# A change to a kernel

A Trainium2 kernel in raw Bass. Each change is traced through the code before it is run; then its result is given, and at the end why.

## The inputs

From the reference program:

~~~python
kernel_name = 'mk_prb_d1_jaxref_r8_603534'
_drawn_inputs = setup_inputs
def setup_inputs(seed: int=0):
    np.random.seed(seed)
    _w = jnp.asarray
    def _L0_attn_setup():
        import jax, jax.numpy as jnp
        import numpy as np
        N_HEAD = 16
        MIN_CTX = 32
        FULL_CTX = 128
        def _pruning_ratio(T):
            if T < MIN_CTX:
                return 1.0
            if T >= FULL_CTX:
                return 0.2
            progress = (T - MIN_CTX) / (FULL_CTX - MIN_CTX)
            return 0.5 - 0.3 * progress
        key = jax.random.key(seed)
        ks = jax.random.split(key, 3)
        B, T, C = (2, 256, 128)
        x = jax.random.normal(ks[0], (B, T, C), jnp.float32)
        w_attn = jax.random.normal(ks[1], (3 * C, C), jnp.float32) * 0.02
        b_attn = jnp.zeros((3 * C,), jnp.float32)
        w_proj = jax.random.normal(ks[2], (C, C), jnp.float32) * 0.02
        b_proj = jnp.zeros((C,), jnp.float32)
        return {'x': x, 'w_attn': w_attn, 'b_attn': b_attn, 'w_proj': w_proj, 'b_proj': b_proj}
    _L0_attn_in = _L0_attn_setup()
    def _L0_ffn_setup():
        import jax, jax.numpy as jnp
        import numpy as np
        B, S, D_MODEL, D_FF, E, R, TOP_K = (4, 256, 128, 512, 8, 16, 2)
        key = jax.random.key(seed)
        ks = jax.random.split(key, 9)
        sd = 1.0 / np.sqrt(D_MODEL)
        return {'hidden_states': jax.random.normal(ks[0], (B, S, D_MODEL), jnp.float32), 'wi': jax.random.normal(ks[1], (D_FF, D_MODEL), jnp.float32) * sd, 'bi': jax.random.normal(ks[2], (D_FF,), jnp.float32) * 0.01, 'wo': jax.random.normal(ks[3], (D_MODEL, D_FF), jnp.float32) * (1.0 / np.sqrt(D_FF)), 'bo': jax.random.normal(ks[4], (D_MODEL,), jnp.float32) * 0.01, 'lora_A': jax.random.normal(ks[5], (E, R, D_MODEL), jnp.float32) * sd, 'lora_B': jax.random.normal(ks[6], (E, D_FF, R), jnp.float32) * 0.02, 'gate_w': jax.random.normal(ks[7], (E, D_MODEL), jnp.float32) * sd, 'gate_b': jax.random.normal(ks[8], (E,), jnp.float32) * 0.01}
    _L0_ffn_in = _L0_ffn_setup()
    _d = {'L0_attn_x': _L0_attn_in['x'], 'L0_attn_w_attn': _L0_attn_in['w_attn'], 'L0_attn_b_attn': _L0_attn_in['b_attn'], 'L0_attn_w_proj': _L0_attn_in['w_proj'], 'L0_attn_b_proj': _L0_attn_in['b_proj'], 'L0_ffn_wi': _L0_ffn_in['wi'], 'L0_ffn_bi': _L0_ffn_in['bi'], 'L0_ffn_wo': _L0_ffn_in['wo'], 'L0_ffn_bo': _L0_ffn_in['bo'], 'L0_ffn_lora_A': _L0_ffn_in['lora_A'], 'L0_ffn_lora_B': _L0_ffn_in['lora_B'], 'L0_ffn_gate_w': _L0_ffn_in['gate_w'], 'L0_ffn_gate_b': _L0_ffn_in['gate_b']}
    _x0 = _d['L0_attn_x']
    _d['L0_attn_x'] = jax.random.normal(jax.random.fold_in(jax.random.key(seed), 1), (8, 512, 128), dtype=_x0.dtype)
    del _x0
    return _d
def setup_inputs(seed=0):
    import zlib
    import numpy as np
    out = dict(_drawn_inputs(seed))
    spreads = {'L0_attn_b_attn': (0.0, 0.531), 'L0_attn_b_proj': (0.0, 0.1)}
    factors = {'L0_attn_w_attn': 8.0,
     'L0_attn_w_proj': 3.586,
     'L0_ffn_bi': 8.0,
     'L0_ffn_bo': 6.371,
     'L0_ffn_gate_b': 23.412}
    for name, (base, spread) in spreads.items():
        noise = np.random.default_rng([zlib.crc32(name.encode()), seed]).standard_normal(out[name].shape)
        drawn = base * np.exp(spread * noise) if base else spread * noise
        out[name] = jnp.asarray(drawn.astype(out[name].dtype))
    for name, factor in factors.items():
        out[name] = (out[name] * factor).astype(out[name].dtype)
    return out
~~~

## The kernel

This version passes the check below. Parts that the changes do not touch are left out, as marked.

~~~python
from contextlib import ExitStack
import concourse.bass as bass
from concourse import mybir
F32 = mybir.dt.float32
BF16 = mybir.dt.bfloat16
ALU = mybir.AluOpType
ACT = mybir.ActivationFunctionType
# ... lines 8 to 13 stand in the diff
NF = FF // P
KEEP = max(1, int(T * 0.2)) - 1
SCALE = 1.0 / HD ** 0.5
EPS = 1e-5
BIG = 1.0e30
MARK = -3.0e38
FAST = 2
SLACK = 8 * FAST
HALVINGS = 8
REACH = 1.25
AIM = KEEP - SLACK / 2 + 0.5
PADS = SLACK
ROUNDS = -(-KEEP // 8)
WIDE = PADS + T
VW = HD + 1
# ... lines 29 to 31 left out
ROWS = 96
UNITS = [(a, h, 4 // w) for a, w in ((0, 1), (1, 2), (2, 4), (3, 4)) for h in range(0, NH, 4 // w)]
NU = len(UNITS)
LAST = [max(u for u in range(NU) if UNITS[u][0] == a) for a in range(NA)]
HEADS_TO = [sum(x[2] for x in UNITS[:u + 1]) for u in range(NU)]
OFF = [P * a * (a + 1) // 2 for a in range(NA + 1)]
FOFF = [sum(T - P * x for x in range(c)) for c in range(NA + 1)]
NS_RING, NT_RING, NM_RING = 3, 2, 2
# ... lines 40 to 55 stand in the diff
        jobs = [(-1, (name, 0), "act") for name in SETUP_JOBS] if setup else []
# ... lines 57 to 63 stand in the diff
        for i, (t, key, who) in enumerate(jobs):
            self.at.setdefault(t, []).append(key)
# ... lines 66 to 74 left out
def build(nc, x, w_attn, b_attn, w_proj, b_proj, wi, bi, wo, bo, lora_a, lora_b, gate_w, gate_b, out):
    ctx = ExitStack()
    with ctx:
# ... lines 78 to 82 left out
        ident16 = sb("ident16", [P, P], BF16)
        ones = sb("ones", [P, T])
        later = sb("later", [P, 2, T])
        causal = sb("causal", [P, P])
        minus_half = sb("minus_half", [P, NA])
# ... lines 88 to 107 left out
        wi_t = sb("wi_t", [C, FF])
        wo_t = sb("wo_t", [P, NF, C])
        b_t = sb("b_t", [NE * R, FF])
        a_t = sb("a_t", [C, NE * R])
# ... lines 112 to 116 left out
        xs = sb("xs", [P, 2, NA, C])
        stats = sb("stats", [P, NA, 6])
        mv = sb("mv", [P, NA, 2])
        var = sb("var", [P, NA])
        rstd = sb("rstd", [P, NA])
        xn = sb("xn", [P, NA, C])
        xnt = sb("xnt", [C, 2, T])
        qk32 = sb("qk32", [P, 2, T])
        parts = sb("parts", [P, 2, 3, T], BF16)
        qs = sb("qs", [ROWS, 2, NH, T], BF16)
        ks = sb("ks", [ROWS, 2, NH, T], BF16)
        va = sb("va", [P, 2, NA, NH * VW])
        s0 = sb("s0", [P, FOFF[NA]])
        ft = sb("ft", [P, FOFF[NA]])
        nf = sb("nf", [P, OFF[NA]])
        work = sb("work", [P, NA, WIDE])
        junk = sb("junk", [P, 2, T], BF16)
        greatest = sb("greatest", [P, NA])
        halves = sb("halves", [P, HALVINGS, NA])
        cut = sb("cut", [P, NA])
        above = sb("above", [P, NA])
# ... lines 138 to 140 left out
        flag = sb("flag", [1, 1])
# ... lines 142 to 148 left out
        top8 = sb("top8", [P, NA, 8])
        mask = sb("mask", [P, 2, OFF[NA]])
        logit = sb("logit", [P, NA, NE])
        less = sb("less", [P, NA, NE + 1])
        expd = sb("expd", [P, NA, NE + 1])
        eq = sb("eq", [P, NA, NE])
        tie = sb("tie", [P, NA, NE])
        hot = sb("hot", [P, 2, NA, NE])
        best = sb("best", [P, 4, NA])
        den = sb("den", [P, NA])
        vsum = sb("vsum", [P, 2, NA])
        rest = sb("rest", [P, 2, T])
        hot_x = sb("hot_x", [P, 2, 2, NA, NE * R], BF16)
# ... lines 162 to 165 left out
        down = sb("down", [P, NA, C])
# ... lines 167 to 174 left out
        ps_s = [bank(f"ps_s{i}") for i in range(NS_RING)]
# ... lines 176 to 184 left out
        w_in, x_in, const, w_prep = s["w_in"], s["x_in"], s["const"], s["w_prep"]
        scored, masked, shifted, turned = s["scored"], s["masked"], s["shifted"], s["turned"]
        weighed, summed, normed = s["weighed"], s["summed"], s["normed"]
        m_full, act_read, dve_read = s["m_full"], s["act_read"], s["dve_read"]
        varred, rooted, xn_done, split, stacked = s["varred"], s["rooted"], s["xn_done"], s["split"], s["stacked"]
        less_done, exp_done, hot_done, hot_wide = s["less_done"], s["exp_done"], s["hot_done"], s["hot_wide"]
        scanned, nf_done, selected, mask_done = s["scanned"], s["nf_done"], s["selected"], s["mask_done"]
        h_sum, stored = s["h_sum"], s["stored"]
        dve_chain, pool_chain, act_chain, sel = s["dve_chain"], s["pool_chain"], s["act_chain"], s["sel"]
        zeroed, halved, counted, rested, parted = s["zeroed"], s["halved"], s["counted"], s["rested"], s["parted"]
        again = s["again"]
        x_d = x.rearrange("b (a p) c -> b p a c", p=P)
# ... lines 197 to 204 stand in the diff
                eng.wait_ge(m_full, full(name, k))
            def wait_read(eng, name, k):
                who, n = plan.reads[name, k]
                eng.wait_ge(act_read if who == "act" else dve_read, n)
            def m_bank(name, k):
                return ps_m[plan.place[name, k] % NM_RING]
            with nc.Block() as block:
# ... lines 212 to 218 stand in the diff
                def _(sp):
                    if setup:
                        sp.dma_start(xs[:, 0, :, :], x_d[0]).then_inc(x_in, 16)
                        sp.dma_start(raw_attn, w_attn.rearrange("(t p) c -> p t c", p=P)).then_inc(w_in, 16)
                        sp.dma_start(raw_wi, wi.rearrange("(f p) c -> p f c", p=P)).then_inc(w_in, 16)
                        sp.dma_start(raw_wo, wo).then_inc(w_in, 16)
# ... lines 225 to 227 left out
                        sp.dma_start(raw_a, lora_a.rearrange("e r c -> (e r) c")).then_inc(w_in, 16)
                        sp.dma_start(raw_wp, w_proj).then_inc(w_in, 16)
                        sp.dma_start(raw_gate[:, :], gate_w).then_inc(w_in, 16)
                        sp.dma_start(raw_bi[:, :], bi.rearrange("(f p) -> f p", p=P)).then_inc(w_in, 16)
                        sp.dma_start(raw_bqk[:, :], b_attn[0:2 * P].rearrange("(t p) -> t p", p=P)).then_inc(w_in, 16)
                        sp.dma_start(bias_row[:, 0:P], b_attn[2 * P:3 * P].rearrange("(o p) -> o p", o=1))\
                            .then_inc(w_in, 16)
# ... lines 235 to 250 stand in the diff
                                sp.wait_ge(split, 2 * k + t + 1)
                                stack, part = ((qs, Q_PART), (ks, K_PART))[t]
                                for j in range(len(part)):
                                    sp.dma_start(stack[8 * j:8 * j + 8, into(k), :, :], parts[:, t, part[j], :])\
# ... lines 255 to 260 stand in the diff
                        store(sp, steps - 1, 1)
                        sp.wait_ge(stored, 32 * steps)
                    sp.wait_ge(stacked, 192 * preps)
                @block.gpsimd
                def _(pool):
                    chain = [0]
                    def link(ins):
                        chain[0] += 1
                        ins.then_inc(pool_chain, 1)
                        pool.wait_ge(pool_chain, chain[0])
                    if setup:
# ... lines 272 to 279 left out
                        for j in range(2):
                            link(nc.gpsimd.affine_select(out=later[:, j, :], in_=later[:, j, :], compare_op=ALU.is_gt,
                                                         fill=0.0, base=0, pattern=[[1, T]], channel_multiplier=-1))
                        link(nc.gpsimd.affine_select(out=later[:, 0, :], in_=later[:, 0, :], compare_op=ALU.is_gt,
                                                     fill=0.0, base=0, pattern=[[0, T]], channel_multiplier=1))
                        link(nc.gpsimd.memset(causal[:, :], 0.0))
                        link(nc.gpsimd.affine_select(out=causal[:, :], in_=causal[:, :], compare_op=ALU.is_ge,
                                                     fill=-BIG, base=0, pattern=[[-1, P]], channel_multiplier=1))
                        link(nc.gpsimd.iota(query[:, :], pattern=[[P, NA]], base=1, channel_multiplier=1,
                                            allow_small_or_imprecise_dtypes=True))
# ... lines 290 to 295 stand in the diff
                            a, h0, g = UNITS[o]
                            w = P * (a + 1)
                            for j in range(g):
                                col = ar[:, t % NA_RING, w * j:w * j + w]
# ... lines 300 to 336 stand in the diff
                                    wait_read(pool, f"h{f}1", k)
                                    if f == 0 and k >= 1:
                                        wait_full(pool, "down", k - 1)
                                    nc.gpsimd.tensor_tensor(hsum[:, f, :], h[:, 2 * (f % 2), :], h[:, 2 * (f % 2) + 1, :],
                                                            ALU.add).then_inc(h_sum, 1)
                @block.scalar
                def _(act):
                    chain = [0]
                    def link(ins):
                        chain[0] += 1
                        ins.then_inc(act_chain, 1)
# ... lines 348 to 350 left out
                    if setup:
# ... lines 352 to 370 left out
                        copy(bqk_col[:, 0:1], m[:, 268:269], "small", 0, False, scale=SCALE)
# ... lines 372 to 377 stand in the diff
                            if plan.reads[name, n][0] != "act":
# ... lines 379 to 412 left out
                        if 0 <= u < NU * steps:
                            a, h0, g = UNITS[u % NU]
                            act.wait_ge(turned, u + 1)
                            if u >= NP_RING:
                                act.wait_ge(summed, u - NP_RING + 1)
# ... lines 418 to 446 stand in the diff
                        i_place = plan.place[name, n]
                        if i_place >= NM_RING:
                            wait_read(pe, *plan.last[i_place - NM_RING])
# ... lines 450 to 498 left out
                        elif name == "flag":
                            pe.wait_ge(sel, n + 1)
                            last = nc.tensor.matmul(m[0:1, 0:NA], ones[:, 0:1], bad[:, 0, :], start=True, stop=True)
                        elif name[0] == "f":
                            a = int(name[1])
                            pe.wait_ge(scanned, NA * (n + 1))
                            for j in range(a + 1):
# ... lines 506 to 522 stand in the diff
                                                    skip_group_check=(j == 1))
                        elif name == "down":
# ... lines 525 to 543 left out
                        last.then_inc(m_full, 1)
                    def score(u):
                        k, o = divmod(u, NU)
                        a, h0, g = UNITS[o]
                        w = P * (a + 1)
                        if o == 0 and k >= 1:
                            pe.wait_ge(stacked, 192 * k)
                        if u >= NS_RING:
# ... lines 552 to 559 stand in the diff
                        a, h0, g = UNITS[o]
                        pe.wait_ge(shifted, NH * NA * k + HEADS_TO[o])
                        if u >= NT_RING:
                            pe.wait_ge(weighed, u - NT_RING + 1)
                        for j in range(g * (a + 1)):
                            last = nc.tensor.transpose(ps_t[u % NT_RING][:, P * j:P * j + P],
                                                       ar[:, u % NA_RING, P * j:P * j + P], ident[:, :])
                        last.then_inc(turned, 1)
                    def weigh(u):
                        k, o = divmod(u, NU)
                        a, h0, g = UNITS[o]
                        pe.wait_ge(weighed, u + 1)
                        if h0 == 0 and NA * k + a >= 1:
                            pe.wait_ge(normed, NA * k + a)
                        for j in range(g):
                            hh = h0 + j
# ... lines 576 to 582 stand in the diff
                            fill(name, 0)
                    for t in range(end):
                        for name, n in plan.at.get(t, []):
                            fill(name, n)
# ... lines 587 to 593 left out
                def _(dve):
                    chain = [0]
                    def link(ins):
                        chain[0] += 1
                        ins.then_inc(dve_chain, 1)
                        dve.wait_ge(dve_chain, chain[0])
# ... lines 600 to 621 left out
                    def moments(n):
                        c = into(n)
                        dve.wait_ge(x_in, 16 * (n + 1))
                        for a in range(NA):
                            last = nc.vector.bn_stats(stats[:, a, :], xs[:, c, a, :])
                            last.then_inc(dve_chain, 1)
                            chain[0] += 1
                        dve.wait_ge(dve_chain, chain[0])
                        for a in range(NA):
                            nc.vector.bn_aggr(mv[:, a, :], stats[:, a, :]).then_inc(dve_chain, 1)
                            chain[0] += 1
                        dve.wait_ge(dve_chain, chain[0])
                        nc.vector.tensor_scalar(var[:, :], mv[:, :, 1], EPS, None, ALU.add).then_inc(varred, 1)
                    def normalise(n):
                        dve.wait_ge(rooted, n + 1)
                        if n >= 1:
                            wait_full(dve, "xt", n - 1)
                        for a in range(NA):
                            nc.vector.tensor_scalar(xn[:, a, :], xs[:, into(n), a, :], mv[:, a, 0:1], rstd[:, a:a + 1],
                                                    ALU.subtract, ALU.mult).then_inc(xn_done, 1)
# ... lines 642 to 670 left out
                    def share(n):
                        dve.wait_ge(exp_done, n + 1)
                        link(nc.vector.tensor_reduce(den[:, :], expd[:, :, 0:NE], AX, ALU.add))
                        link(nc.vector.reciprocal(den[:, :], den[:, :]))
                        c = into(n)
                        link(nc.vector.tensor_scalar(vsum[:, c, :], expd[:, :, NE:NE + 1].rearrange("p a o -> p (a o)"),
                                                     1.0, None, ALU.add))
                        link(nc.vector.tensor_tensor(vsum[:, c, :], vsum[:, c, :], den[:, :], ALU.mult))
# ... lines 679 to 694 left out
                    def search_start(n):
                        dve.wait_ge(dve_read, plan.reads[f"f{NA - 1}", n][1])
                        link(nc.vector.tensor_tensor(step_to[:, :], greatest[:, :], reach[:, :], ALU.mult))
                        for r in range(HALVINGS):
                            link(nc.vector.tensor_scalar(halves[:, r, :], step_to[:, :], 0.5 ** (r + 1), None, ALU.mult))
                        nc.vector.tensor_copy(cut[:, :], halves[:, 0, :]).then_inc(halved, 1)
                    def search_count(n, r):
# ... lines 702 to 706 left out
                        for a in (0, 1):
                            w = P * (a + 1)
                            chain[0] += 1
                            nc.vector.tensor_scalar(work[:, a, PADS:PADS + w], nf[:, OFF[a]:OFF[a + 1]], cut[:, a:a + 1],
                                                    None, ALU.is_lt, ALU.add, accum_out=above[:, a:a + 1])\
                                .then_inc(dve_chain, 1)
                    def search_step(n, r):
                        dve.wait_ge(dve_chain, chain[0])
                        dve.wait_ge(counted, 2 * HALVINGS * n + 2 * (r + 1))
                        link(nc.vector.tensor_tensor(step_to[:, :], above[:, :], few[:, :], ALU.is_ge))
# ... lines 717 to 723 stand in the diff
                        for a in range(NA):
                            chain[0] += 1
# ... lines 726 to 731 stand in the diff
                                                            in1=count[:, :], op0=ALU.mult, op1=ALU.add))
                        link(nc.vector.tensor_scalar(bad[:, 1, :], bad[:, 1, :], KEEP - SLACK - 0.5, None, ALU.is_lt))
                        nc.vector.tensor_tensor(bad[:, 0, :], bad[:, 0, :], bad[:, 1, :], ALU.add).then_inc(sel, 1)
                        link(nc.vector.tensor_scalar(count[:, :], count[:, :], SLACK - KEEP, None, ALU.add))
                        link(nc.vector.tensor_tensor(pads01[:, :, :], pad_no[:, :, :],
# ... lines 737 to 759 stand in the diff
                        dve.wait_ge(dve_read, plan.reads["flag", n][1])
                        link(nc.vector.tensor_copy(flag_i[:, :], flag[:, :]))
                        failed = dve.value_load(flag_i[0:1, 0:1])
                        with dve.If(failed > 0):
                            dve.sem_clear(again)
                            nc.vector.memset(work[:, :, 0:PADS], MARK).then_inc(again, 1)
                            dve.wait_ge(again, 1)
                            nc.vector.memset(work[:, :, 0:8 * ROUNDS - KEEP], 1.0e37).then_inc(again, 1)
# ... lines 768 to 780 left out
                    def penalties():
                        for a in range(NA):
                            data = work[:, a, PADS:PADS + P * (a + 1)]
                            nc.vector.tensor_scalar(data, data, MARK / 2, -BIG, ALU.is_gt, ALU.mult).then_inc(selected, 1)
                    for t in range(end):
                        k, o = divmod(t, NU)
                        for name, n in plan.at.get(t, []):
# ... lines 788 to 790 left out
                            if name == "v":
# ... lines 792 to 795 left out
                                elif n >= 1:
                                    dve.wait_ge(summed, NU * n)
# ... lines 798 to 803 left out
                            elif name == "gate":
                                route(n)
                            elif name[0] == "s":
# ... lines 807 to 813 stand in the diff
                                if n >= 1 and a == 0:
                                    dve.wait_ge(mask_done, NA * n)
                                nc.vector.tensor_scalar(nf[:, OFF[a]:OFF[a + 1]], m[:, 0:P * (a + 1)], -1.0, None,
                                                        ALU.mult, ALU.min, accum_out=greatest[:, a:a + 1])\
                                    .then_inc(dve_read, 1)
                            elif name[0:4] == "mask":
# ... lines 820 to 824 left out
                                nc.vector.tensor_tensor(zm[:, j, :], m[:, :], z[:, :], ALU.mult).then_inc(dve_read, 1)
                            elif name == "down":
# ... lines 827 to 834 stand in the diff
                                wait_full(dve, name, n)
                                wait_read(dve, "down", n)
# ... lines 837 to 842 left out
                        if k < steps:
                            a, h0, g = UNITS[o]
# ... lines 845 to 848 left out
                            if h0 == 0 and k >= 1:
                                dve.wait_ge(mask_done, NA * (k - 1) + a + 1)
# ... lines 851 to 857 stand in the diff
                                if t == NU * kk + LAST[a] + LAG_P:
                                    dve.wait_ge(summed, NU * kk + LAST[a] + 1)
                                    if kk >= 1:
                                        wait_full(dve, f"yt{a}", kk - 1)
                                    o3 = ps_o[:, 0:NH * VW].rearrange("p (h d) -> p h d", d=VW)
                                    link(nc.vector.reciprocal(rec[:, :].rearrange("p (h o) -> p h o", o=1),
                                                              o3[:, :, HD:VW]))
                                    nc.vector.tensor_tensor(
# ... lines 866 to 897 stand in the diff
    import numpy as _np
# ... lines 899 to 911 left out
~~~

## The check

Each version is built for the chip and then run in the instruction-level simulator with its race detector on. The run must end, and the outputs must be finite and agree with the reference within bounds. A version can fail by a data race, a semaphore race, a deadlock, NaN or inf, wrong values, a read of memory that it has not written, or a refusal by the build. The simulator fills memory that was never written with NaN and refuses most reads of bytes that still belong to an earlier tile.

## Change 1, to the kernel above

~~~diff
--- before.py
+++ after.py
@@ -8,6 +8,7 @@
 AX = mybir.AxisListType.X
 P = 128
 B, T, C = 8, 512, 128
+STEPS = 4
 NH, HD = 16, 8
 NA = T // P
 FF, NE, R = 512, 8, 16
@@ -40,16 +41,22 @@
 NA_RING, NP_RING = 6, 4
 LAG_T, LAG_P = 3, 6
 TAIL = 12
-HIDDEN_AT = (12, 19, 25, 31)
-FFN_JOBS = [("z", 1, "act"), ("mask0", 5, "dve"), ("mask1", 9, "dve")] + \
+HIDDEN_AT = (14, 18, 22, 26)
+FFN_JOBS = [("z", 1, "act"), ("mask0", 2, "dve"), ("mask1", 3, "dve")] + \
     [(f"h{f}{j}", HIDDEN_AT[f] + j, "act") for f in range(NF) for j in range(2)] + \
-    [("down", 37, "dve")]
+    [("down", 31, "dve")]
 ATT_JOBS = [(f"yt{a}", LAST[a] + LAG_P + 2, "act") for a in range(NA)] + \
     [("proj0", 39, "dve"), ("proj1", LAST[3] + LAG_P + 4, "dve")]
-PREP_JOBS = [("xt", 2, "act"), ("q", 3, "act"), ("k", 4, "act"), ("v", 7, "dve"), ("gate", 8, "dve")] + \
-    [(f"s{c}", 11 + c, "dve") for c in range(NA)] + [(f"f{a}", 15 + a, "dve") for a in range(NA)] + \
-    [("flag", 38, "dve")]
-SEARCH_AT = 20
+EARLY_JOBS = [("xt", 2, "act"), ("q", 3, "act"), ("k", 4, "act"), ("gate", 8, "dve")]
+LATE_JOBS = [(f"s{c}", c, "dve") for c in range(NA)] + [("v", 4, "dve")] + \
+    [(f"f{a}", 5 + a, "dve") for a in range(NA)] + [("flag", 31, "dve")]
+AHEAD = 10
+SEARCH_AT = 9
+MARK_AT = SEARCH_AT + 2 * HALVINGS
+def early_at(n):
+    return NU * n - AHEAD if n else 0
+def late_at(n):
+    return NU * n + 5 if n else 11
 SETUP_JOBS = ["w_attn", "w_in", "w_out", "lora_b", "small", "rows"]
 class Plan:
     def __init__(self, steps, preps, setup):
@@ -57,7 +64,8 @@
         for k in range(steps):
             jobs += [(NU * k + o, (name, k), who) for name, o, who in FFN_JOBS + ATT_JOBS]
         for n in range(preps):
-            jobs += [(NU * n + o, (name, n), who) for name, o, who in PREP_JOBS]
+            jobs += [(early_at(n) + o, (name, n), who) for name, o, who in EARLY_JOBS]
+            jobs += [(late_at(n) + o, (name, n), who) for name, o, who in LATE_JOBS]
         jobs.sort(key=lambda x: x[0])
         self.at, self.number, self.place, self.reads, self.last = {}, {}, {}, {}, []
         counts = {"act": 0, "dve": 0}
@@ -197,8 +205,12 @@
         out_d = out.rearrange("b (a p) c -> b p a c", p=P)
         def run_block(i, steps, preps, setup=False):
             plan = Plan(steps, preps, setup)
-            into = (lambda n: 0) if setup else (lambda n: 1 - n)
+            into = (lambda n: 0) if setup else (lambda n: (n + 1) % 2)
             end = NU * max(steps, preps) + (TAIL if steps else 0)
+            def early(t):
+                return [(n, t - early_at(n)) for n in range(preps) if t >= early_at(n)]
+            def late(t):
+                return [(n, t - late_at(n)) for n in range(preps) if t >= late_at(n)]
             def full(name, k):
                 return plan.number[name, k] + 1
             def wait_full(eng, name, k):
@@ -212,7 +224,7 @@
                 def store(sp, k, part):
                     wait_read(sp, ("proj0", "proj1")[part], k)
                     lo, hi = ((0, NA - 1), (NA - 1, NA))[part]
-                    b = i * 2 + k
+                    b = i * STEPS + k
                     sp.dma_start(out_d[bass.ds(b, 1), :, lo:hi, :].rearrange("o p a c -> p (o a) c"),
                                  res[:, lo:hi, :]).then_inc(stored, 16)
                 @block.sync
@@ -235,16 +247,20 @@
                         sp.dma_start(bias_row[:, P:P + NE], gate_b.rearrange("(o p) -> o p", o=1)).then_inc(w_in, 16)
                         sp.dma_start(bp_row[:, :], b_proj.rearrange("(o p) -> o p", o=1)).then_inc(w_in, 16)
                         sp.dma_start(bo_row[:, :], bo.rearrange("(o p) -> o p", o=1)).then_inc(w_in, 16)
+                    def fetch(n):
+                        if n >= 1:
+                            wait_read(sp, "down", n - 1)
+                        b = i * STEPS + (1 + n)
+                        if n == STEPS - 1:
+                            b = (B - STEPS) - i * (B - STEPS)
+                        sp.dma_start(xs[:, into(n), :, :],
+                                     x_d[bass.ds(b, 1)].rearrange("o p a c -> p (o a) c")).then_inc(x_in, 16)
+                    if not setup:
+                        fetch(0)
                     for k in range(max(steps, preps)):
                         if k < preps:
-                            if not setup:
-                                if k >= 1:
-                                    wait_read(sp, "down", k - 1)
-                                b = i * 2 + (1 + k)
-                                sp.dma_start(xs[:, into(k), :, :],
-                                             x_d[bass.ds(b, 1)].rearrange("o p a c -> p (o a) c")).then_inc(x_in, 16)
                             for t in range(2):
-                                if t == 0 and k >= 1 and not setup:
+                                if t == 0 and k >= 1:
                                     sp.wait_ge(scored, NU * k)
                                 if setup:
                                     sp.wait_ge(zeroed, 2)
@@ -255,6 +271,8 @@
                                         .then_inc(stacked, 16)
                         if k >= 1 and steps:
                             store(sp, k - 1, 1)
+                        if not setup and k + 1 < preps:
+                            fetch(k + 1)
                         if k < steps:
                             store(sp, k, 0)
                     if steps:
@@ -290,6 +308,39 @@
                         link(nc.gpsimd.iota(pad_no[:, :, :], pattern=[[0, NA], [1, PADS]], base=0, channel_multiplier=0,
                                             allow_small_or_imprecise_dtypes=True))
                         nc.gpsimd.memset(va[:, :, :, :], 1.0).then_inc(const, 1)
+                    def pool_early(n, e):
+                        if e == 0:
+                            pool.wait_ge(varred, n + 1)
+                            if setup:
+                                pool.wait_ge(pool_chain, chain[0])
+                            nc.gpsimd.tensor_tensor(rstd[:, :], var[:, :], minus_half[:, :], ALU.pow).then_inc(rooted, 1)
+                        if e in (4, 5):
+                            j = e - 4
+                            wait_read(pool, ("q", "k")[j], n)
+                            nc.gpsimd.tensor_tensor(rest[:, j, :], qk32[:, j, :], parts[:, j, 0, :], ALU.subtract)\
+                                .then_inc(rested, 1)
+                        if e in (6, 7):
+                            j = e - 6
+                            pool.wait_ge(parted, 2 * n + j + 1)
+                            nc.gpsimd.tensor_tensor(parts[:, j, 2, :], rest[:, j, :], parts[:, j, 1, :], ALU.subtract)\
+                                .then_inc(split, 1)
+                    def pool_late(n, e):
+                        if 5 <= e < 5 + NA:
+                            a = e - 5
+                            wait_read(pool, f"f{a}", n)
+                            edge = nf[:, OFF[a] + P * a:OFF[a + 1]]
+                            nc.gpsimd.tensor_tensor(edge, edge, causal[:, :], ALU.add).then_inc(nf_done, 1)
+                        if MARK_AT + 7 <= e < MARK_AT + 7 + NA:
+                            a = e - MARK_AT - 7
+                            pool.wait_ge(selected, NA * n + a + 1)
+                            edge = work[:, a, PADS + P * a:PADS + P * a + P]
+                            link(nc.gpsimd.affine_select(out=edge, in_=edge, compare_op=ALU.not_equal, fill=0.0,
+                                                         base=0, pattern=[[-1, P]], channel_multiplier=1))
+                            if not setup:
+                                pool.wait_ge(masked, NH * NA * n)
+                            nc.gpsimd.tensor_tensor(mask[:, into(n), OFF[a]:OFF[a + 1]], nf[:, OFF[a]:OFF[a + 1]],
+                                                    work[:, a, PADS:PADS + P * (a + 1)], ALU.add)\
+                                .then_inc(mask_done, 1)
                     for t in range(end):
                         k, o = divmod(t, NU)
                         if k < steps:
@@ -300,37 +351,10 @@
                                 pool.wait_ge(masked, NH * NA * k + HEADS_TO[o] - g + j + 1)
                                 nc.gpsimd.tensor_scalar(col, col, -1.0, mx[:, t % NA_RING, j:j + 1], ALU.mult, ALU.add)\
                                     .then_inc(shifted, 1)
-                        if k < preps and o == 0:
-                            pool.wait_ge(varred, k + 1)
-                            if setup:
-                                pool.wait_ge(pool_chain, chain[0])
-                            nc.gpsimd.tensor_tensor(rstd[:, :], var[:, :], minus_half[:, :], ALU.pow).then_inc(rooted, 1)
-                        if k < preps and o in (4, 5):
-                            j = o - 4
-                            wait_read(pool, ("q", "k")[j], k)
-                            nc.gpsimd.tensor_tensor(rest[:, j, :], qk32[:, j, :], parts[:, j, 0, :], ALU.subtract)\
-                                .then_inc(rested, 1)
-                        if k < preps and o in (6, 7):
-                            j = o - 6
-                            pool.wait_ge(parted, 2 * k + j + 1)
-                            nc.gpsimd.tensor_tensor(parts[:, j, 2, :], rest[:, j, :], parts[:, j, 1, :], ALU.subtract)\
-                                .then_inc(split, 1)
-                        if k < preps and 15 <= o < 15 + NA:
-                            a = o - 15
-                            wait_read(pool, f"f{a}", k)
-                            edge = nf[:, OFF[a] + P * a:OFF[a + 1]]
-                            nc.gpsimd.tensor_tensor(edge, edge, causal[:, :], ALU.add).then_inc(nf_done, 1)
-                        if k < preps and o == 40:
-                            for a in range(NA):
-                                pool.wait_ge(selected, NA * k + a + 1)
-                                edge = work[:, a, PADS + P * a:PADS + P * a + P]
-                                link(nc.gpsimd.affine_select(out=edge, in_=edge, compare_op=ALU.not_equal, fill=0.0,
-                                                             base=0, pattern=[[-1, P]], channel_multiplier=1))
-                                if not setup:
-                                    pool.wait_ge(masked, NH * NA * k)
-                                nc.gpsimd.tensor_tensor(mask[:, into(k), OFF[a]:OFF[a + 1]], nf[:, OFF[a]:OFF[a + 1]],
-                                                        work[:, a, PADS:PADS + P * (a + 1)], ALU.add)\
-                                    .then_inc(mask_done, 1)
+                        for n, e in early(t):
+                            pool_early(n, e)
+                        for n, e in late(t):
+                            pool_late(n, e)
                         if k < steps:
                             for f in range(NF):
                                 if o == dict((n, q) for n, q, _ in FFN_JOBS)[f"h{f}1"] + 1:
@@ -372,6 +396,31 @@
                         copy(bqk_col[:, 1:2], m[:, 269:270], "small", 0)
                         wait_full(act, "rows", 0)
                         copy(bias_b[:, :], m_bank("rows", 0)[:, 0:P + NE], "rows", 0)
+                    def act_early(n, e):
+                        if e == 9:
+                            act.wait_ge(less_done, n + 1)
+                            nc.scalar.activation(expd[:, :, :], less[:, :, :], ACT.Exp).then_inc(exp_done, 1)
+                            if n >= 1:
+                                wait_full(act, "mask1", n - 1)
+                            for j in range(2):
+                                nc.scalar.activation(
+                                    hot_x[:, into(n), j].rearrange("p a (e r) -> p (a e) r", r=R),
+                                    hot[:, j].rearrange("p a (e o) -> p (a e) o", o=1).to_broadcast([P, NA * NE, R]),
+                                    ACT.Identity).then_inc(hot_wide, 1)
+                        if e in (5, 6):
+                            j = e - 5
+                            act.wait_ge(rested, 2 * n + j + 1)
+                            nc.scalar.activation(parts[:, j, 1, :], rest[:, j, :], ACT.Identity).then_inc(parted, 1)
+                    def act_late(n, e):
+                        if SEARCH_AT <= e < MARK_AT and (e - SEARCH_AT) % 2 == 0:
+                            r = (e - SEARCH_AT) // 2
+                            act.wait_ge(halved, (HALVINGS + 1) * n + r + 1)
+                            if r == 0:
+                                act.wait_ge(nf_done, NA * (n + 1))
+                            for a in (2, 3):
+                                nc.scalar.activation(junk[:, a - 2, 0:P * (a + 1)], nf[:, OFF[a]:OFF[a + 1]], ACT.Sign,
+                                                     bias=cut[:, a:a + 1], scale=-1.0, accum_out=above[:, a:a + 1])\
+                                    .then_inc(counted, 1)
                     for t in range(end):
                         k, o = divmod(t, NU)
                         for name, n in plan.at.get(t, []):
@@ -418,29 +467,10 @@
                             w = P * (a + 1) * g
                             nc.scalar.activation(pr[:, u % NP_RING, 0:w], ps_t[u % NT_RING][:, 0:w], ACT.Exp, scale=-1.0)\
                                 .then_inc(weighed, 1)
-                        if k < preps and o == 9:
-                            act.wait_ge(less_done, k + 1)
-                            nc.scalar.activation(expd[:, :, :], less[:, :, :], ACT.Exp).then_inc(exp_done, 1)
-                            if k >= 1 and not setup:
-                                wait_full(act, "mask1", k - 1)
-                            for j in range(2):
-                                nc.scalar.activation(
-                                    hot_x[:, into(k), j].rearrange("p a (e r) -> p (a e) r", r=R),
-                                    hot[:, j].rearrange("p a (e o) -> p (a e) o", o=1).to_broadcast([P, NA * NE, R]),
-                                    ACT.Identity).then_inc(hot_wide, 1)
-                        if k < preps and o in (5, 6):
-                            j = o - 5
-                            act.wait_ge(rested, 2 * k + j + 1)
-                            nc.scalar.activation(parts[:, j, 1, :], rest[:, j, :], ACT.Identity).then_inc(parted, 1)
-                        if k < preps and SEARCH_AT <= o < SEARCH_AT + 2 * HALVINGS and (o - SEARCH_AT) % 2 == 0:
-                            r = (o - SEARCH_AT) // 2
-                            act.wait_ge(halved, (HALVINGS + 1) * k + r + 1)
-                            if r == 0:
-                                act.wait_ge(nf_done, NA * (k + 1))
-                            for a in (2, 3):
-                                nc.scalar.activation(junk[:, a - 2, 0:P * (a + 1)], nf[:, OFF[a]:OFF[a + 1]], ACT.Sign,
-                                                     bias=cut[:, a:a + 1], scale=-1.0, accum_out=above[:, a:a + 1])\
-                                    .then_inc(counted, 1)
+                        for n, e in early(t):
+                            act_early(n, e)
+                        for n, e in late(t):
+                            act_late(n, e)
                 @block.tensor
                 def _(pe):
                     def fill(name, n):
@@ -506,17 +536,17 @@
                                 at = FOFF[j] + P * (a - j)
                                 last = nc.tensor.transpose(m[:, P * j:P * j + P], ft[:, at:at + P], ident[:, :])
                         elif name == "z":
-                            last = nc.tensor.matmul(m[:, :], a_t[:, :], xnt[:, n, :], start=True, stop=True)
+                            last = nc.tensor.matmul(m[:, :], a_t[:, :], xnt[:, n % 2, :], start=True, stop=True)
                         elif name[0:4] == "mask":
                             j = int(name[4])
                             for a in range(NA):
-                                last = nc.tensor.matmul(m[:, P * a:P * a + P], hot_x[:, n, j, a, :], ident16[:, :],
+                                last = nc.tensor.matmul(m[:, P * a:P * a + P], hot_x[:, n % 2, j, a, :], ident16[:, :],
                                                         start=True, stop=True)
                         elif name[0] == "h":
                             f, j = int(name[1]), int(name[2])
                             wait_read(pe, f"mask{j}", n)
                             if j == 0:
-                                nc.tensor.matmul(m[:, :], wi_t[:, P * f:P * f + P], xnt[:, n, :], start=True, stop=False)
+                                nc.tensor.matmul(m[:, :], wi_t[:, P * f:P * f + P], xnt[:, n % 2, :], start=True, stop=False)
                             else:
                                 wait_read(pe, f"h{f}0", n)
                             last = nc.tensor.matmul(m[:, :], b_t[:, P * f:P * f + P], zm[:, j, :], start=False, stop=True,
@@ -552,8 +582,8 @@
                             kk, oo = divmod(u - NS_RING, NU)
                             pe.wait_ge(masked, NH * NA * kk + HEADS_TO[oo])
                         for j in range(g):
-                            last = nc.tensor.matmul(ps_s[u % NS_RING][:, w * j:w * j + w], qs[:, k, h0 + j, P * a:P * a + P],
-                                                    ks[:, k, h0 + j, 0:w], start=True, stop=True)
+                            last = nc.tensor.matmul(ps_s[u % NS_RING][:, w * j:w * j + w], qs[:, k % 2, h0 + j, P * a:P * a + P],
+                                                    ks[:, k % 2, h0 + j, 0:w], start=True, stop=True)
                         last.then_inc(scored, 1)
                     def turn(u):
                         k, o = divmod(u, NU)
@@ -576,7 +606,7 @@
                             for c in range(a + 1):
                                 at = P * ((a + 1) * j + c)
                                 last = nc.tensor.matmul(ps_o[:, VW * hh:VW * hh + VW], pr[:, u % NP_RING, at:at + P],
-                                                        va[:, k, c, VW * hh:VW * hh + VW], start=(c == 0), stop=(c == a))
+                                                        va[:, k % 2, c, VW * hh:VW * hh + VW], start=(c == 0), stop=(c == a))
                         last.then_inc(summed, 1)
                     if setup:
                         for name in SETUP_JOBS:
@@ -717,7 +747,7 @@
                         link(nc.vector.scalar_tensor_tensor(out=step_to[:, :], in0=step_to[:, :], scalar=-0.5,
                                                             in1=halves[:, r, :], op0=ALU.add, op1=ALU.mult))
                         nc.vector.tensor_tensor(cut[:, :], cut[:, :], step_to[:, :], ALU.add).then_inc(halved, 1)
-                    def search_end(n):
+                    def under_threshold(n):
                         dve.wait_ge(halved, (HALVINGS + 1) * (n + 1))
                         link(nc.vector.scalar_tensor_tensor(out=cut[:, :], in0=all_low[:, :], scalar=-BIG / 10,
                                                             in1=cut[:, :], op0=ALU.mult, op1=ALU.add))
@@ -726,6 +756,7 @@
                             nc.vector.tensor_scalar(work[:, a, PADS:PADS + P * (a + 1)], nf[:, OFF[a]:OFF[a + 1]],
                                                     cut[:, a:a + 1], None, ALU.is_ge, ALU.add,
                                                     accum_out=count[:, a:a + 1]).then_inc(dve_chain, 1)
+                    def in_reach():
                         dve.wait_ge(dve_chain, chain[0])
                         link(nc.vector.tensor_scalar(bad[:, 0, :], count[:, :], KEEP + 0.5, None, ALU.is_gt))
                         link(nc.vector.scalar_tensor_tensor(out=bad[:, 1, :], in0=all_low[:, :], scalar=1000.0,
@@ -737,23 +768,23 @@
                                                      count[:, :].rearrange("p (a o) -> p a o", o=1)
                                                      .to_broadcast([P, NA, PADS]), ALU.is_lt))
                         link(nc.vector.tensor_scalar(work[:, :, 0:PADS], pads01[:, :, :], 3.1e38, MARK, ALU.mult, ALU.add))
+                    def marks():
                         for a in range(NA):
                             chain[0] += 1
                             data = work[:, a, PADS:PADS + P * (a + 1)]
                             nc.vector.scalar_tensor_tensor(out=data, in0=data, scalar=MARK, in1=nf[:, OFF[a]:OFF[a + 1]],
                                                            op0=ALU.mult, op1=ALU.add).then_inc(dve_chain, 1)
                         dve.wait_ge(dve_chain, chain[0])
-                    def rounds():
-                        for _ in range(FAST):
-                            for a in range(NA):
-                                chain[0] += 1
-                                nc.vector.max(top8[:, a, :], work[:, a, 0:PADS + P * (a + 1)]).then_inc(dve_chain, 1)
-                            for a in range(NA):
-                                dve.wait_ge(dve_chain, chain[0] - (NA - 1) + a)
-                                row = work[:, a, 0:PADS + P * (a + 1)]
-                                nc.vector.match_replace(row, top8[:, a, :], row, MARK).then_inc(dve_chain, 1)
-                            chain[0] += NA
-                            dve.wait_ge(dve_chain, chain[0])
+                    def one_round():
+                        for a in range(NA):
+                            chain[0] += 1
+                            nc.vector.max(top8[:, a, :], work[:, a, 0:PADS + P * (a + 1)]).then_inc(dve_chain, 1)
+                        for a in range(NA):
+                            dve.wait_ge(dve_chain, chain[0] - (NA - 1) + a)
+                            row = work[:, a, 0:PADS + P * (a + 1)]
+                            nc.vector.match_replace(row, top8[:, a, :], row, MARK).then_inc(dve_chain, 1)
+                        chain[0] += NA
+                        dve.wait_ge(dve_chain, chain[0])
                     def rounds_from_scratch(n):
                         wait_full(dve, "flag", n)
                         nc.vector.tensor_reduce(flag[:, :], m_bank("flag", n)[0:1, 0:NA], AX, ALU.add).then_inc(dve_read, 1)
@@ -807,7 +838,6 @@
                                 forget(n, int(name[1]))
                             elif name == "flag":
                                 rounds_from_scratch(n)
-                                penalties()
                             elif name[0] == "f":
                                 a = int(name[1])
                                 wait_full(dve, name, n)
@@ -827,8 +857,8 @@
                                 wait_full(dve, name, n)
                                 for a in range(NA):
                                     ins = nc.vector.scalar_tensor_tensor(
-                                        out=down[:, a, :], in0=m[:, P * a:P * a + P], scalar=vsum[:, n, a:a + 1],
-                                        in1=xs[:, n, a, :], op0=ALU.mult, op1=ALU.add)
+                                        out=down[:, a, :], in0=m[:, P * a:P * a + P], scalar=vsum[:, n % 2, a:a + 1],
+                                        in1=xs[:, n % 2, a, :], op0=ALU.mult, op1=ALU.add)
                                 ins.then_inc(dve_read, 1)
                             elif name[0:4] == "proj":
                                 lo, hi = ((0, NA - 1), (NA - 1, NA))[int(name[4])]
@@ -851,7 +881,7 @@
                             for j in range(g):
                                 nc.vector.tensor_tensor_reduce(
                                     out=ar[:, t % NA_RING, w * j:w * j + w], in0=ps_s[t % NS_RING][:, w * j:w * j + w],
-                                    in1=mask[:, k, OFF[a]:OFF[a + 1]], scale=1.0, scalar=MARK, op0=ALU.add, op1=ALU.max,
+                                    in1=mask[:, k % 2, OFF[a]:OFF[a + 1]], scale=1.0, scalar=MARK, op0=ALU.add, op1=ALU.max,
                                     accum_out=mx[:, t % NA_RING, j:j + 1]).then_inc(masked, 1)
                         for kk in range(steps):
                             for a in range(NA):
@@ -866,32 +896,38 @@
                                         y[:, a, :, :], o3[:, :, 0:HD],
                                         rec[:, :].rearrange("p (h o) -> p h o", o=1).to_broadcast([P, NH, HD]), ALU.mult)\
                                         .then_inc(normed, 1)
-                        if k < preps:
-                            if o == 0:
-                                moments(k)
+                        for n, e in early(t):
+                            if e == 0:
+                                moments(n)
                                 if setup:
                                     constants()
-                            if o == 1:
-                                normalise(k)
-                            if o == 10:
-                                share(k)
-                            if o == SEARCH_AT - 1:
-                                search_start(k)
-                            if SEARCH_AT <= o < SEARCH_AT + 2 * HALVINGS:
-                                (search_step if (o - SEARCH_AT) % 2 else search_count)(k, (o - SEARCH_AT) // 2)
-                            if o == SEARCH_AT + 2 * HALVINGS:
-                                search_end(k)
-                            if o == SEARCH_AT + 2 * HALVINGS + 1:
-                                rounds()
+                            if e == 1:
+                                normalise(n)
+                            if e == 10:
+                                share(n)
+                        for n, e in late(t):
+                            if e == SEARCH_AT - 1:
+                                search_start(n)
+                            if SEARCH_AT <= e < MARK_AT:
+                                (search_step if (e - SEARCH_AT) % 2 else search_count)(n, (e - SEARCH_AT) // 2)
+                            if e == MARK_AT:
+                                under_threshold(n)
+                            if e == MARK_AT + 1:
+                                in_reach()
+                            if e == MARK_AT + 2:
+                                marks()
+                            if MARK_AT + 3 <= e < MARK_AT + 3 + FAST:
+                                one_round()
+                            if e == 32:
+                                penalties()
             with nc.Block() as clear:
                 @clear.sync
                 def _(sp):
                     for one in s.values():
                         sp.sem_clear(one)
         run_block(0, 0, 1, setup=True)
-        with nc.Fori(0, B // 2 - 1) as i:
-            run_block(i, 2, 2)
-        run_block(B // 2 - 1, 2, 1)
+        with nc.Fori(0, B // STEPS) as i:
+            run_block(i, STEPS, STEPS)
 _INS = ['L0_attn_x', 'L0_attn_w_attn', 'L0_attn_b_attn', 'L0_attn_w_proj', 'L0_attn_b_proj', 'L0_ffn_wi', 'L0_ffn_bi',
         'L0_ffn_wo', 'L0_ffn_bo', 'L0_ffn_lora_A', 'L0_ffn_lora_B', 'L0_ffn_gate_w', 'L0_ffn_gate_b']
 def kernel(**inputs):
~~~

### Trace

1. Hunks in order.
   - Constants: `STEPS = 4`; FFN jobs are moved (`mask0`, `mask1` to 2 and 3, hidden to 14..27, `down` to 31). `PREP_JOBS` becomes `EARLY_JOBS` and `LATE_JOBS` with `early_at`, `late_at`, `SEARCH_AT = 9` and `MARK_AT`.
   - `Plan`: prep jobs take the new times on the `ps_m` ring.
   - `run_block`: `into` becomes `(n + 1) % 2`; helpers `early(t)` and `late(t)` are added; `end` keeps its formula.
   - SP: `b = i * STEPS + k`; `fetch(n)` writes `xs`, and stacks write `qs`, `ks`.
   - Pool: `pool_early` (`rstd`, `rest`, `parts`) and `pool_late` (`nf`, `work`, `mask`).
   - Scalar: `act_early`, `act_late` (`expd`, `hot_x`, `parts`, `junk`, `above`).
   - PE: `xnt`, `hot_x`, `qs`, `ks`, `va` are indexed by step parity.
   - DVE: `search_end` and `rounds` are divided; `penalties` leaves the flag job; `vsum`, `xs`, `mask` are indexed by parity.
   - Driver: setup, then two trips of `run_block(i, STEPS, STEPS)`.

2. Numbers. `UNITS` has 4 + 8 + 16 + 16 = 44 entries, so `NU` = 44 and `LAST` = 3, 11, 27, 43. `MARK_AT` = 9 + 16 = 25. In the loop, early starts are 0, 34, 78, 122 and late starts 11, 49, 93, 137. `end` = 176 + 12 = 188. In setup, `steps` = 0 and `preps` = 1.

3. Is `xs` overwritten too early? `fetch(1)` writes slot 0 and has `wait_read(sp, "down", n - 1)`, the DVE read of slot 0 by step 0 at t=31. `moments(1)` at t=34 waits `x_in` for 32. `fetch(2)` writes slot 1 after down of step 1 at t=75, before t=78. `fetch(3)` comes after t=119, before t=122. The order of SP entries (`fetch(1)`, `store(0,0)`, stacks of prep 1) asks nothing of a later DVE tick than its users need.

4. Batches. With i=0, the fetches are 1, 2, 3 and then `(B - STEPS) - 0` = 4, which goes to slot 0 for the next trip. With i=1, they are 5, 6, 7 and then 0, in bounds and unused. Outputs are 0..3 and 4..7. Coverage is complete.

5. Do the stacks overwrite live `qs`? Prep 1 writes slot 0 after `sp.wait_ge(scored, NU * k)` with 44, all step 0 scores. Step 2 waits `stacked` 384. Prep 2 waits `scored` 88 for slot 1. Twelve DMAs of 16 per prep give 192, which matches. Nothing here forms a cycle, since prep 1's stacks wait for no score beyond step 0's 44.

6. Early reuse on the other buffers. `xt` of prep 1 rewrites `xnt` slot 0 at t=36; the last PE read of it, `h31` of step 0, fills at t=27 and ACT evacuates that bank before it reaches `xt`. `hot_x` slot 0 is rewritten at t=43 behind `wait_full(act, "mask1", n - 1)`. `vsum` slot 0 is written at t=44 after down at t=31 on DVE, with a linked chain. `va` slot 0 is written at t=53 behind `dve.wait_ge(summed, NU * n)`, 44, reached around t=49. These all hold.

7. Late phase in the loop. For n=0, `in_reach` is at t=37, rounds at t=39 and 40, flag at t=42, penalties at t=43. Pool writes `mask` slot 1 for a = 0..3 at t=43, 44, 45, 46. Step 1's mask add waits `mask_done` `NA * (k - 1) + a + 1`, which is 1 to 4. DVE needs a=0 at t=44, a=1 at t=48, so no cycle. For n=3, the mask writes are at t=169..172, under 188. For n=1, `pool.wait_ge(masked, NH * NA * n)` asks 64, all of step 0. The `work` reuse at t=58 follows the f0 wait `dve.wait_ge(mask_done, NA * n)`.

8. Search counts. `halved` rises 1 + 8 = 9 per prep, as `(HALVINGS + 1) * n + r + 1` expects. `counted` rises 16 per prep. ACT's first count waits `nf_done` for 4(n+1), supplied by Pool at e=5..8, one tick before e=9. The counts agree.

9. Does setup run all of its late phase? `end = NU * max(steps, preps) + (TAIL if steps else 0)` = 44 + 0, so the last tick is t=43. `late_at(0)` returns 11, also in setup. The last e is 43 - 11 = 32. DVE penalties at `e == 32` do run, so `selected` reaches 4.

10. Pool's mask branch is `if MARK_AT + 7 <= e < MARK_AT + 7 + NA`, e = 32..35, with `a = e - MARK_AT - 7`. In setup, only e=32 occurs, so only a=0 is written: `mask[:, 0, OFF[0]:OFF[1]]`, columns 0 to 127. The values a=1, 2, 3 need t=44, 45, 46, beyond `range(44)`. The removed block did all four with `for a in range(NA)` at o=40, so setup used to fill columns 0 to 1279. Setup has no wait on `mask_done` 4 in the printed lines, so it ends normally.

11. Who else writes slot 0 before its first read? In the first loop block, prep 0 writes slot 1; prep 1 writes slot 0 from t=81. Step 0 reads `in1=mask[:, k % 2, OFF[a]:OFF[a + 1]]` at t=4 with a=1, columns 128 to 383, then a=2 and a=3 up to t=43. For k=0 the guard `if h0 == 0 and k >= 1` does not wait. Some Pool setup lines are left out, but the printed mask writer is this branch alone.

12. Effect. The unwritten mask bytes hold NaN. `op0=ALU.add` puts NaN into `ar` and the maximum may carry it into `mx`; then Pool subtracts, PE transposes, and ACT applies Exp. Rows of blocks a=1..3 of batch 0 are non-finite from their first masked score. The a=0 block is sound. Batch 4 in the second trip gets a complete slot 0 from prep 3.

13. Weighing. The slot and semaphore rotations of the four-step loop hold. The setup truncation is certain on every schedule: three of four mask blocks are never produced and are consumed from t=4 of the first step on. The cause is an unwritten read; since never-written memory is filled with NaN and not described as refused on access, the expected first sign is NaN in the DVE result on the way. A report as an unwritten read is the nearest alternative.

Verdict before the run: it produces NaN or inf (chance of passing: 4 in 100).

### Result

The version read memory that it had not written, or went out of bounds.

~~~text
RuntimeError: Attempt to read data for sbuf tensor mask (id: 67) accessed memory that's uninitialized
~~~

## Trying a fix

Steps 9 to 12 found this fault. The message's uninitialized `mask` is the tensor whose slot 0 the setup run fills only for a=0, because `range(44)` stops before Pool's e=33, 34 and 35. Setup needs those ticks as well: t=44, 45 and 46, which the `TAIL` of 12 covers.

~~~diff
--- before.py
+++ after.py
@@ -207,5 +207,5 @@
             plan = Plan(steps, preps, setup)
             into = (lambda n: 0) if setup else (lambda n: (n + 1) % 2)
-            end = NU * max(steps, preps) + (TAIL if steps else 0)
+            end = NU * max(steps, preps) + TAIL
             def early(t):
                 return [(n, t - early_at(n)) for n in range(preps) if t >= early_at(n)]
~~~

Setup now ends at 56, so Pool reaches e=35 and writes all four blocks of `mask` slot 0, with `selected` at 4 from t=43. No setup job or fetch is added, and `steps` = 0 keeps the printed attention branches idle. The loop's `end` stays 188. The remaining risk is a second fault in the four-step overlap, since the failed run stopped at its first read of an unwritten block of `mask` and some buffer guards are left out. Chance of passing: 79 in 100.

The patched version passed the check.

The run confirms the cure in the simulator; the patched version was not run on a chip. Setup now has ticks 44 to 46, in which Pool writes the remaining three blocks of `mask` slot 0. Nothing of the change is given up: no wait is added, and the loop's `end` stays 188. The feared second fault in the four-step overlap did not show. That the added setup ticks start no other work rests partly on loop lines left out; for those, only the passing run speaks.

## Why change 1 failed

The rule for the DVE's read of `mask` here is that every byte it reads is written first; it comes from the message, and the missing writes come from the code. Before the change, Pool's `for a in range(NA)` did all four blocks in the single tick `o == 40`, inside setup's 44 ticks.

A chip would be harmed too: the scores of row blocks 1 to 3 of batch 0 would be added to whatever SBUF held (not run).

The trace in hindsight. The forecast found the real cause, but it expected the wrong first sign. Steps 9 to 11 decided it.

Step 13 is false where it says "not described as refused on access" and "the expected first sign is NaN". The simulator refused the read, so the NaN path of step 12 never came to be.

Step 6 is false in "the last PE read of it, `h31` of step 0". The `h` branch reads `xnt` only for `j == 0`, so the last printed read is by `h30`, at t=26. The conclusion, reuse at t=36, is not changed.

The refused read settles the doubt raised in step 11: no left-out line had filled the whole of slot 0. Step 6 rests partly on DVE and ACT lines left out. The patched version shares the rotations cleared in steps 3 to 8, and its run named no second fault.

To carry over. When one-tick work is spread over several ticks or shifted by a start offset, compare its last tick with the loop bound of every caller, above all a setup call with a shorter bound, and list which slots are left unwritten before their first read.
